# Moving the weight and bias loads to the sync engine's queue and placing the waits for them in the first layer-1 step

A Trainium2 kernel in raw Bass, reviewed for correctness before it was run.

## The reference

~~~python
import numpy as np
import jax
import jax.numpy as jnp
def _softmax(x, axis=-1):
    return jax.nn.softmax(x, axis=axis)
def _gelu(x):
    return jax.nn.gelu(x, approximate=True)
def _silu(x):
    return jax.nn.silu(x)
def _sigmoid(x):
    return jax.nn.sigmoid(x)
def _layernorm(x, axis=-1, eps=1e-05):
    m = jnp.mean(x, axis=axis, keepdims=True)
    v = jnp.var(x, axis=axis, keepdims=True)
    return (x - m) / jnp.sqrt(v + eps)
def _scatter_add(tgt, idx, src, axis=0):
    return tgt.at[idx].add(src)
def _segment_sum(src, seg, n):
    return jax.ops.segment_sum(src, seg, n)
kernel_name = 'mk_dlrm_tower_d1_rec_r8_143b3e'
def setup_inputs(seed: int=0):
    np.random.seed(seed)
    _w = jnp.asarray
    def _rec_inputs():
        import jax
        import jax.numpy as jnp
        _tk = jax.random.key(seed)
        ids = jnp.stack([jax.random.randint(jax.random.fold_in(_tk, 200 + f), (512,), 0, v, jnp.int32) for f, v in enumerate([125000, 1250, 1000, 12500, 1250, 12500, 1000, 12500, 1250, 12500, 1250, 12500, 1250, 1250, 1000, 1000, 1000, 12500, 1000, 1250, 12500, 1250, 12500, 1000, 1250, 1000])], axis=1)
        tbl_0 = 0.05 * jax.random.normal(jax.random.fold_in(_tk, 500 + 0), (125000, 128), jnp.float32)
        tbl_1 = 0.05 * jax.random.normal(jax.random.fold_in(_tk, 500 + 1), (1250, 128), jnp.float32)
        tbl_2 = 0.05 * jax.random.normal(jax.random.fold_in(_tk, 500 + 2), (1000, 128), jnp.float32)
        tbl_3 = 0.05 * jax.random.normal(jax.random.fold_in(_tk, 500 + 3), (12500, 128), jnp.float32)
        tbl_4 = 0.05 * jax.random.normal(jax.random.fold_in(_tk, 500 + 4), (1250, 128), jnp.float32)
        tbl_5 = 0.05 * jax.random.normal(jax.random.fold_in(_tk, 500 + 5), (12500, 128), jnp.float32)
        tbl_6 = 0.05 * jax.random.normal(jax.random.fold_in(_tk, 500 + 6), (1000, 128), jnp.float32)
        tbl_7 = 0.05 * jax.random.normal(jax.random.fold_in(_tk, 500 + 7), (12500, 128), jnp.float32)
        tbl_8 = 0.05 * jax.random.normal(jax.random.fold_in(_tk, 500 + 8), (1250, 128), jnp.float32)
        tbl_9 = 0.05 * jax.random.normal(jax.random.fold_in(_tk, 500 + 9), (12500, 128), jnp.float32)
        tbl_10 = 0.05 * jax.random.normal(jax.random.fold_in(_tk, 500 + 10), (1250, 128), jnp.float32)
        tbl_11 = 0.05 * jax.random.normal(jax.random.fold_in(_tk, 500 + 11), (12500, 128), jnp.float32)
        tbl_12 = 0.05 * jax.random.normal(jax.random.fold_in(_tk, 500 + 12), (1250, 128), jnp.float32)
        tbl_13 = 0.05 * jax.random.normal(jax.random.fold_in(_tk, 500 + 13), (1250, 128), jnp.float32)
        tbl_14 = 0.05 * jax.random.normal(jax.random.fold_in(_tk, 500 + 14), (1000, 128), jnp.float32)
        tbl_15 = 0.05 * jax.random.normal(jax.random.fold_in(_tk, 500 + 15), (1000, 128), jnp.float32)
        tbl_16 = 0.05 * jax.random.normal(jax.random.fold_in(_tk, 500 + 16), (1000, 128), jnp.float32)
        tbl_17 = 0.05 * jax.random.normal(jax.random.fold_in(_tk, 500 + 17), (12500, 128), jnp.float32)
        tbl_18 = 0.05 * jax.random.normal(jax.random.fold_in(_tk, 500 + 18), (1000, 128), jnp.float32)
        tbl_19 = 0.05 * jax.random.normal(jax.random.fold_in(_tk, 500 + 19), (1250, 128), jnp.float32)
        tbl_20 = 0.05 * jax.random.normal(jax.random.fold_in(_tk, 500 + 20), (12500, 128), jnp.float32)
        tbl_21 = 0.05 * jax.random.normal(jax.random.fold_in(_tk, 500 + 21), (1250, 128), jnp.float32)
        tbl_22 = 0.05 * jax.random.normal(jax.random.fold_in(_tk, 500 + 22), (12500, 128), jnp.float32)
        tbl_23 = 0.05 * jax.random.normal(jax.random.fold_in(_tk, 500 + 23), (1000, 128), jnp.float32)
        tbl_24 = 0.05 * jax.random.normal(jax.random.fold_in(_tk, 500 + 24), (1250, 128), jnp.float32)
        tbl_25 = 0.05 * jax.random.normal(jax.random.fold_in(_tk, 500 + 25), (1000, 128), jnp.float32)
        _rk = jax.random.fold_in(_tk, 7)
        r_bottom_output = -0.000520686 + 1.00062 * jax.random.normal(jax.random.fold_in(_rk, 101), (512, 128), jnp.float32)
        W_top1 = 0.0456912 * jax.random.normal(jax.random.fold_in(_tk, 801), (479, 512), jnp.float32)
        W_top2 = 0.0441942 * jax.random.normal(jax.random.fold_in(_tk, 802), (512, 256), jnp.float32)
        W_top3 = 0.0625 * jax.random.normal(jax.random.fold_in(_tk, 803), (256, 1), jnp.float32)
        b_top1 = jnp.zeros((512,), jnp.float32)
        b_top2 = jnp.zeros((256,), jnp.float32)
        return (r_bottom_output, ids, tbl_0, tbl_1, tbl_2, tbl_3, tbl_4, tbl_5, tbl_6, tbl_7, tbl_8, tbl_9, tbl_10, tbl_11, tbl_12, tbl_13, tbl_14, tbl_15, tbl_16, tbl_17, tbl_18, tbl_19, tbl_20, tbl_21, tbl_22, tbl_23, tbl_24, tbl_25, W_top1, b_top1, W_top2, b_top2, W_top3)
    r_bottom_output, ids, tbl_0, tbl_1, tbl_2, tbl_3, tbl_4, tbl_5, tbl_6, tbl_7, tbl_8, tbl_9, tbl_10, tbl_11, tbl_12, tbl_13, tbl_14, tbl_15, tbl_16, tbl_17, tbl_18, tbl_19, tbl_20, tbl_21, tbl_22, tbl_23, tbl_24, tbl_25, W_top1, b_top1, W_top2, b_top2, W_top3 = _rec_inputs()
    def _L0_rec_setup():
        import jax, jax.numpy as jnp
        import numpy as np
        NUM_FEATURES = 27
        _TRIU_I, _TRIU_J = np.triu_indices(NUM_FEATURES, k=1)
        key = jax.random.key(seed)
        k1, k2 = jax.random.split(key)
        bottom_output = jax.random.normal(k1, (2048, 128), dtype=jnp.float32)
        embeddings = jax.random.normal(k2, (2048, 26, 128), dtype=jnp.float32)
        return {'bottom_output': bottom_output, 'embeddings': embeddings}
    _L0_rec_all = _L0_rec_setup()
    _L0_rec_in = {k: v for k, v in _L0_rec_all.items() if k in ()}
    del _L0_rec_all
    return {'r_bottom_output': r_bottom_output, 'ids': ids, 'tbl_0': tbl_0, 'tbl_1': tbl_1, 'tbl_2': tbl_2, 'tbl_3': tbl_3, 'tbl_4': tbl_4, 'tbl_5': tbl_5, 'tbl_6': tbl_6, 'tbl_7': tbl_7, 'tbl_8': tbl_8, 'tbl_9': tbl_9, 'tbl_10': tbl_10, 'tbl_11': tbl_11, 'tbl_12': tbl_12, 'tbl_13': tbl_13, 'tbl_14': tbl_14, 'tbl_15': tbl_15, 'tbl_16': tbl_16, 'tbl_17': tbl_17, 'tbl_18': tbl_18, 'tbl_19': tbl_19, 'tbl_20': tbl_20, 'tbl_21': tbl_21, 'tbl_22': tbl_22, 'tbl_23': tbl_23, 'tbl_24': tbl_24, 'tbl_25': tbl_25, 'W_top1': W_top1, 'b_top1': b_top1, 'W_top2': W_top2, 'b_top2': b_top2, 'W_top3': W_top3}
def reference(r_bottom_output, ids, tbl_0, tbl_1, tbl_2, tbl_3, tbl_4, tbl_5, tbl_6, tbl_7, tbl_8, tbl_9, tbl_10, tbl_11, tbl_12, tbl_13, tbl_14, tbl_15, tbl_16, tbl_17, tbl_18, tbl_19, tbl_20, tbl_21, tbl_22, tbl_23, tbl_24, tbl_25, W_top1, b_top1, W_top2, b_top2, W_top3):
    import jax
    import jax.numpy as jnp
    def _L0_rec_ref(bottom_output, embeddings):
        import jax, jax.numpy as jnp
        import numpy as np
        NUM_FEATURES = 27
        _TRIU_I, _TRIU_J = np.triu_indices(NUM_FEATURES, k=1)
        all_emb = jnp.concatenate([bottom_output[:, None, :], embeddings], axis=1)
        gram = jnp.einsum('bfd,bgd->bfg', all_emb, all_emb)
        return gram[:, _TRIU_I, _TRIU_J]
    e = jnp.stack([tbl_0[ids[:, 0]], tbl_1[ids[:, 1]], tbl_2[ids[:, 2]], tbl_3[ids[:, 3]], tbl_4[ids[:, 4]], tbl_5[ids[:, 5]], tbl_6[ids[:, 6]], tbl_7[ids[:, 7]], tbl_8[ids[:, 8]], tbl_9[ids[:, 9]], tbl_10[ids[:, 10]], tbl_11[ids[:, 11]], tbl_12[ids[:, 12]], tbl_13[ids[:, 13]], tbl_14[ids[:, 14]], tbl_15[ids[:, 15]], tbl_16[ids[:, 16]], tbl_17[ids[:, 17]], tbl_18[ids[:, 18]], tbl_19[ids[:, 19]], tbl_20[ids[:, 20]], tbl_21[ids[:, 21]], tbl_22[ids[:, 22]], tbl_23[ids[:, 23]], tbl_24[ids[:, 24]], tbl_25[ids[:, 25]]], axis=1)
    z = _L0_rec_ref(r_bottom_output, e)
    z = z.reshape(z.shape[0], -1)
    h = jnp.concatenate([z, r_bottom_output], axis=1)
    h = jnp.maximum(h @ W_top1 + b_top1, 0.0)
    h = jnp.maximum(h @ W_top2 + b_top2, 0.0)
    y = h @ W_top3
    return y
_drawn_inputs = setup_inputs
def setup_inputs(seed=0):
    import zlib
    import numpy as np
    out = dict(_drawn_inputs(seed))
    spreads = {'b_top1': (0.0, 0.1), 'b_top2': (0.0, 0.1)}
    factors = {}
    for name, (base, spread) in spreads.items():
        noise = np.random.default_rng([zlib.crc32(name.encode()), seed]).standard_normal(out[name].shape)
        drawn = base * np.exp(spread * noise) if base else spread * noise
        out[name] = jnp.asarray(drawn.astype(out[name].dtype))
    for name, factor in factors.items():
        out[name] = (out[name] * factor).astype(out[name].dtype)
    return out
~~~

## The kernel before

This version passed the check below.

~~~python
from contextlib import ExitStack
import concourse.bass as bass
from concourse import mybir
F32 = mybir.dt.float32
F32R = mybir.dt.float32r
I32 = mybir.dt.int32
ACT = mybir.ActivationFunctionType
ALU = mybir.AluOpType
P = 128
D = 128
B = 512
TILES = B // P
F = 27
H1, H2 = 512, 256
TABLE_ROWS = [125000, 1250, 1000, 12500, 1250, 12500, 1000, 12500, 1250, 12500, 1250, 12500, 1250,
              1250, 1000, 1000, 1000, 12500, 1000, 1250, 12500, 1250, 12500, 1000, 1250, 1000]
ONE_HOT_GROUPS = [(2, 6), (14, 15), (16, 18), (23, 25)]
OH_P = 125
ONE_HOT = [f for group in ONE_HOT_GROUPS for f in group]
CHUNKS = [TABLE_ROWS[group[0]] // OH_P for group in ONE_HOT_GROUPS]
GROUPS = len(ONE_HOT_GROUPS)
MAX_CHUNKS = max(CHUNKS)
CHUNK_BASE = [sum(CHUNKS[:g]) for g in range(GROUPS + 1)]
MAX_COLS = max(len(group) * m * 128 for group, m in zip(ONE_HOT_GROUPS, CHUNKS))
PIECES = 2
WARM_UP = 16
OH_RING = 4
GATHERED = [f for f in range(F - 1) if f not in ONE_HOT]
N_GATHERED = len(GATHERED)
BATCHES = -(-N_GATHERED // 4)
BATCH_SLOTS = [range(N_GATHERED * n // BATCHES, N_GATHERED * (n + 1) // BATCHES) for n in range(BATCHES)]
SLOT_FEATURE = [f + 1 for f in GATHERED] + [f + 1 for f in ONE_HOT] + [0]
BOTTOM_SLOT = F - 1
SIDE = 4
SLOTS = 32
PER_BANK = 16
GRAM_BANKS = P // PER_BANK
GRAM_RING = 4
DUMPS = 2
K_STEPS = 14
F_PER_CHUNK = 9
Z_CHUNKS = 3
Z_FS = [9, 9, 8]
Z_ROWS = [n * K_STEPS for n in Z_FS]
def program(nc, ids_rows, ids_cols, tables, bottom_t, w1_pairs, w1_bottom, b1, w2, b2, w3, out):
    dump = nc.dram_tensor("gram_dump", (TILES, SLOTS, F, P), F32, kind="Internal").ap()
    ctx = ExitStack()
    with ctx:
        def sb(name, shape, dt=F32):
            return ctx.enter_context(nc.sbuf_tensor(name, shape, dt))
        def sem(name):
            return ctx.enter_context(nc.semaphore(name))
        ids_sb = sb("ids_sb", [P, TILES * len(GATHERED)], I32)
        rows_sb = sb("rows_sb", [P, 2, len(GATHERED), D])
        ident = sb("ident", [P, P])
        feat = sb("feat", [P, TILES, P, SLOTS])
        raw = sb("raw", [OH_P, 2, MAX_COLS])
        hi = sb("hi", [OH_P, 2, MAX_COLS], F32R)
        lo = sb("lo", [OH_P, 2, MAX_COLS], F32R)
        ids_bc = sb("ids_bc", [OH_P, len(ONE_HOT) * B], I32)
        row_no = {m: sb(f"row_no_{m}", [OH_P, m]) for m in sorted(set(CHUNKS))}
        one_hot = sb("one_hot", [OH_P, OH_RING, 2 * B], F32R)
        bottom_sb = sb("bottom_sb", [P, B])
        gram_sb = sb("gram_sb", [P, F, P])
        z = sb("z", [P, 2, Z_CHUNKS, P])
        w1p_sb = sb("w1p_sb", [P, Z_CHUNKS, H1])
        w1b_sb = sb("w1b_sb", [P, H1])
        w2_sb = sb("w2_sb", [P, H1 // P, H2])
        w3_sb = sb("w3_sb", [P, H2 // P])
        b1_sb = sb("b1_sb", [P, H1 // P])
        b2_sb = sb("b2_sb", [P, H2 // P])
        h1_sb = sb("h1_sb", [P, 2, H1 // P, P])
        h2_sb = sb("h2_sb", [P, 2, H2 // P, P])
        y_sb = sb("y_sb", [1, B])
        bank = [ctx.enter_context(nc.psum_tensor(f"bank{i}", [P, 512], F32)) for i in range(8)]
        oh_bank = [[bank[0], bank[1]], [bank[2], bank[3]]]
        gram_bank = bank[0:GRAM_RING]
        tr_bank = [bank[4], bank[5]]
        mlp_bank = [bank[6], bank[7]]
        y_ps = bank[6][0:1, 256:256 + P]
        s_ids = sem("s_ids")
        s_rows = [sem(f"s_rows{q}") for q in range(TILES * BATCHES)]
        s_raw = [[sem(f"s_raw{i}_{h}") for h in range(PIECES)] for i in range(2)]
        s_ids_bc = [sem(f"s_ids_bc{g}") for g in range(GROUPS)]
        s_weights = sem("s_weights")
        s_bottom = sem("s_bottom")
        s_row_no = sem("s_row_no")
        s_ident = sem("s_ident")
        s_pad = sem("s_pad")
        s_hi = sem("s_hi")
        s_lo = sem("s_lo")
        s_one_hot = sem("s_one_hot")
        s_one_hot_used = sem("s_one_hot_used")
        s_lookup = sem("s_lookup")
        s_bottom_in = sem("s_bottom_in")
        s_transposed = sem("s_transposed")
        s_batch_in = sem("s_batch_in")
        s_gram = sem("s_gram")
        s_gram_dve = sem("s_gram_dve")
        s_gram_act = sem("s_gram_act")
        s_dump = [sem(f"s_dump{t}") for t in range(TILES)]
        s_z = [sem(f"s_z{t}") for t in range(TILES)]
        s_l1 = sem("s_l1")
        s_h1_act = sem("s_h1_act")
        s_h1_dve = sem("s_h1_dve")
        s_l2 = sem("s_l2")
        s_h2_act = sem("s_h2_act")
        s_h2_dve = sem("s_h2_dve")
        s_l3 = sem("s_l3")
        s_y = sem("s_y")
        s_out = sem("s_out")
        block = ctx.enter_context(nc.Block())
        N_L1, N_L2 = H1 // P, H2 // P
        def unit_ps(n_units, n):
            half, nth = divmod(n, n_units // 2)
            return mlp_bank[half][:, nth * P:(nth + 1) * P]
        def piece(t, g, h):
            m, tabs = CHUNKS[g], len(ONE_HOT_GROUPS[g])
            a, b = m * h // PIECES, m * (h + 1) // PIECES
            return t[:, g % 2, 0:tabs * m * D].rearrange("p (e c) -> p e c", e=tabs)[:, :, a * D:b * D]
        def gram_block(u, j):
            src = gram_bank[u % GRAM_RING][j * SLOTS:(j + 1) * SLOTS, 0:SIDE * SIDE * F]
            src = src.rearrange("p (n k g) -> p k g n", n=SIDE, k=SIDE)[:, j, :, :]
            t, b = u // GRAM_BANKS, u % GRAM_BANKS * PER_BANK
            dst = gram_sb[t * SLOTS:(t + 1) * SLOTS, :, b:b + PER_BANK].rearrange("p g (n k) -> p k g n", k=SIDE)[:, j, :, :]
            return src, dst
        @block.sync
        def _(sp):
            sp.dma_start(ids_sb[:, :], ids_rows).then_inc(s_ids, 16)
            for g, group in enumerate(ONE_HOT_GROUPS):
                if g >= 2:
                    sp.wait_ge(s_lo, PIECES * (g - 1))
                m = CHUNKS[g]
                for h in range(PIECES):
                    for e, f in enumerate(group):
                        a, b = m * h // PIECES, m * (h + 1) // PIECES
                        src = tables[f].rearrange("(p c) d -> p c d", c=m)[:, a:b, :]
                        dst = piece(raw, g, h)[:, e, :].rearrange("p (c d) -> p c d", d=D)
                        sp.dma_start(dst, src).then_inc(s_raw[g % 2][h], 16)
            for t in range(TILES):
                for h in range(DUMPS):
                    fills = GRAM_BANKS * t + GRAM_BANKS * (h + 1) // DUMPS
                    sp.wait_ge(s_gram_dve, fills // 2)
                    sp.wait_ge(s_gram_act, fills // 2)
                    cols = slice(P * h // DUMPS, P * (h + 1) // DUMPS)
                    sp.dma_start(dump[t, :, :, cols], gram_sb[t * SLOTS:(t + 1) * SLOTS, :, cols]).then_inc(s_dump[t], 16)
                sp.wait_ge(s_dump[t], 16 * DUMPS)
                if t >= 2:
                    sp.wait_ge(s_l1, 2 * (t - 1))
                for c in range(Z_CHUNKS):
                    src = bass.AP(dump.tensor, t * SLOTS * F * P + c * F_PER_CHUNK * (F + 1) * P + P,
                                  [[(F + 1) * P, Z_FS[c]], [P, K_STEPS], [1, P]])
                    sp.dma_start(z[0:Z_ROWS[c], t % 2, c, :], src).then_inc(s_z[t], 16)
            sp.wait_ge(s_y, TILES)
            sp.dma_start(out.rearrange("(a b) n -> a (b n)", a=1), y_sb[:, :]).then_inc(s_out, 16)
            sp.wait_ge(s_out, 16)
        @block.gpsimd
        def _(pool):
            pool.memset(ident[:, :], 0.0).then_inc(s_ident, 1)
            for m in row_no:
                pool.iota(row_no[m][:, :], pattern=[[1, m]], base=0, channel_multiplier=m,
                          allow_small_or_imprecise_dtypes=True).then_inc(s_row_no, 1)
            pool.wait_ge(s_ident, 1)
            pool.affine_select(out=ident[:, :], in_=ident[:, :], compare_op=ALU.not_equal, fill=1.0,
                               base=0, pattern=[[-1, P]], channel_multiplier=1).then_inc(s_ident, 1)
            pool.wait_ge(s_ids, 16)
            for q in range(TILES * BATCHES):
                t, n = divmod(q, BATCHES)
                if t >= 2:
                    pool.wait_ge(s_transposed, q - 2 * BATCHES + 1)
                for s in BATCH_SLOTS[n]:
                    at = t * N_GATHERED + s
                    pool.indirect_dma_start(
                        out=rows_sb[:, t % 2, s, :], out_offset=None, in_=tables[GATHERED[s]][:, :],
                        in_offset=bass.IndirectOffsetOnAxis(ap=ids_sb[:, at:at + 1], axis=0),
                    ).then_inc(s_rows[q], 16)
        @block.tensor
        def _(pe):
            def lookup(g):
                if g >= 2:
                    pe.wait_ge(s_lookup, g - 1)
                m = CHUNKS[g]
                for c in range(m):
                    for h in range(PIECES):
                        if c == m * h // PIECES:
                            pe.wait_ge(s_lo, PIECES * g + h + 1)
                    pe.wait_ge(s_one_hot, CHUNK_BASE[g] + c + 1)
                    for e in range(len(ONE_HOT_GROUPS[g])):
                        col = (e * m + c) * D
                        for part in (hi, lo):
                            last = pe.matmul(oh_bank[g % 2][e][:, :], lhsT=part[:, g % 2, col:col + D],
                                             rhs=one_hot[:, (CHUNK_BASE[g] + c) % OH_RING, e * B:(e + 1) * B],
                                             start=(c == 0 and part is hi), stop=(c == m - 1 and part is lo))
                    last.then_inc(s_one_hot_used, 1)
            def transpose(q):
                t, n = divmod(q, BATCHES)
                pe.wait_ge(s_rows[q], 16 * len(BATCH_SLOTS[n]))
                if q >= 2:
                    pe.wait_ge(s_batch_in, q - 1)
                for k, s in enumerate(BATCH_SLOTS[n]):
                    last = pe.transpose(tr_bank[q % 2][:, k * P:(k + 1) * P], rows_sb[:, t % 2, s, :], ident[:, :])
                last.then_inc(s_transposed, 1)
            def gram(t):
                pe.wait_ge(s_batch_in, BATCHES * (t + 1))
                pe.wait_ge(s_lookup, GROUPS)
                pe.wait_ge(s_bottom_in, 1)
                pe.wait_ge(s_pad, 1)
                for u in range(GRAM_BANKS * t, GRAM_BANKS * (t + 1)):
                    if u >= GRAM_RING:
                        pe.wait_ge(s_gram_act if u % 2 else s_gram_dve, (u - GRAM_RING) // 2 + 1)
                    for n in range(SIDE):
                        at = u % GRAM_BANKS * PER_BANK + n * SIDE
                        samples = feat[:, t, at:at + SIDE, :].rearrange("p b f -> p (b f)")
                        last = pe.matmul(gram_bank[u % GRAM_RING][:, n * SIDE * F:(n + 1) * SIDE * F],
                                         lhsT=samples, rhs=feat[:, t, at:at + SIDE, 0:F], start=True, stop=True)
                    last.then_inc(s_gram, 1)
            def layer_1(t):
                if t == 0:
                    pe.wait_ge(s_weights, 16 * 6)
                    pe.wait_ge(s_bottom, 16)
                else:
                    pe.wait_ge(s_h2_dve, t)
                    pe.wait_ge(s_y, t)
                for n in range(N_L1):
                    pe.matmul(unit_ps(N_L1, n), lhsT=w1b_sb[:, n * P:(n + 1) * P],
                              rhs=bottom_sb[:, t * P:(t + 1) * P], start=(n % (N_L1 // 2) == 0), stop=False,
                              skip_group_check=True)
                pe.wait_ge(s_z[t], 16 * Z_CHUNKS)
                for n in range(N_L1):
                    for c in range(Z_CHUNKS):
                        k = Z_ROWS[c]
                        last = pe.matmul(unit_ps(N_L1, n), lhsT=w1p_sb[0:k, c, n * P:(n + 1) * P],
                                         rhs=z[0:k, t % 2, c, :], start=False, stop=(c == Z_CHUNKS - 1),
                                         skip_group_check=True)
                    if n % (N_L1 // 2) == N_L1 // 2 - 1:
                        last.then_inc(s_l1, 1)
            def layer_2(t):
                pe.wait_ge(s_h1_act, N_L1 // 2 * (t + 1))
                pe.wait_ge(s_h1_dve, N_L1 // 2 * (t + 1))
                for n in range(N_L2):
                    for k in range(N_L1):
                        last = pe.matmul(unit_ps(N_L2, n), lhsT=w2_sb[:, k, n * P:(n + 1) * P],
                                         rhs=h1_sb[:, t % 2, k, :], start=(k == 0), stop=(k == N_L1 - 1))
                    last.then_inc(s_l2, 1)
            def layer_3(t):
                pe.wait_ge(s_h2_act, t + 1)
                pe.matmul(y_ps, lhsT=w3_sb[:, 0:1], rhs=h2_sb[:, t % 2, 0, :], start=True, stop=False)
                pe.wait_ge(s_h2_dve, t + 1)
                pe.matmul(y_ps, lhsT=w3_sb[:, 1:2], rhs=h2_sb[:, t % 2, 1, :], start=False,
                          stop=True).then_inc(s_l3, 1)
            pe.wait_ge(s_ident, 2)
            for _ in range(WARM_UP):
                pe.matmul(gram_bank[3][:, 0:P], lhsT=ident[:, :], rhs=ident[:, :], start=True, stop=True)
            steps = {"lookup": lookup, "batch": transpose, "gram": gram, "layer 1": layer_1,
                     "layer 2": layer_2, "layer 3": layer_3}
            for step, n in PLAN:
                steps[step](n)
        @block.scalar
        def _(act):
            def split_hi(g):
                if g >= 2:
                    act.wait_ge(s_one_hot_used, CHUNK_BASE[g - 1])
                for h in range(PIECES):
                    act.wait_ge(s_raw[g % 2][h], 16 * sum(len(ONE_HOT_GROUPS[i]) for i in range(g % 2, g + 1, 2)))
                    act.activation(piece(hi, g, h), piece(raw, g, h), ACT.Copy).then_inc(s_hi, 1)
            def lookup_out(g):
                act.wait_ge(s_one_hot_used, CHUNK_BASE[g + 1])
                for e, f in enumerate(ONE_HOT_GROUPS[g]):
                    slot = N_GATHERED + ONE_HOT.index(f)
                    last = act.activation(feat[:, :, :, slot],
                                          oh_bank[g % 2][e][:, :].rearrange("p (t b) -> p t b", t=TILES), ACT.Copy)
                last.then_inc(s_lookup, 1)
            def batch_out(q):
                act.wait_ge(s_transposed, q + 1)
                t, n = divmod(q, BATCHES)
                slots = BATCH_SLOTS[n]
                dst = feat[:, t, :, slots[0]:slots[-1] + 1].rearrange("p b f -> p f b")
                src = tr_bank[q % 2][:, 0:len(slots) * P].rearrange("p (f b) -> p f b", b=P)
                act.activation(dst, src, ACT.Copy).then_inc(s_batch_in, 1)
            def gram_out(t):
                for u in range(GRAM_BANKS * t + 1, GRAM_BANKS * (t + 1), 2):
                    act.wait_ge(s_gram, u + 1)
                    for j in range(SIDE):
                        src, dst = gram_block(u, j)
                        last = act.activation(dst, src, ACT.Copy)
                    last.then_inc(s_gram_act, 1)
            def layer_1_out(t):
                act.wait_ge(s_l1, 2 * t + 1)
                for n in range(N_L1 // 2):
                    act.activation(h1_sb[:, t % 2, n, :], unit_ps(N_L1, n), ACT.Relu,
                                   bias=b1_sb[:, n:n + 1]).then_inc(s_h1_act, 1)
            def layer_2_out(t):
                act.wait_ge(s_l2, 2 * t + 1)
                act.activation(h2_sb[:, t % 2, 0, :], unit_ps(N_L2, 0), ACT.Relu,
                               bias=b2_sb[:, 0:1]).then_inc(s_h2_act, 1)
            def layer_3_out(t):
                act.wait_ge(s_l3, t + 1)
                act.activation(y_sb[:, t * P:(t + 1) * P], y_ps, ACT.Copy).then_inc(s_y, 1)
            def load_ids(g):
                first = ONE_HOT.index(ONE_HOT_GROUPS[g][0])
                cols = slice(first * B, (first + len(ONE_HOT_GROUPS[g])) * B)
                act.dma_start(ids_bc[:, cols], ids_cols[cols].partition_broadcast(OH_P)).then_inc(s_ids_bc[g], 16)
            load_ids(0)
            split_hi(0)
            load_ids(1)
            act.dma_start(bottom_sb[:, :], bottom_t).then_inc(s_bottom, 16)
            split_hi(1)
            act.wait_ge(s_bottom, 16)
            act.activation(feat[:, :, :, BOTTOM_SLOT],
                           bottom_sb[:, :].rearrange("p (t b) -> p t b", t=TILES), ACT.Copy).then_inc(s_bottom_in, 1)
            for g in range(2, GROUPS):
                load_ids(g)
            act.dma_start(w1p_sb[0:Z_ROWS[0], :, :], w1_pairs).then_inc(s_weights, 16)
            act.dma_start(w1b_sb[:, :], w1_bottom).then_inc(s_weights, 16)
            act.dma_start(w2_sb[:, :, :], w2).then_inc(s_weights, 16)
            act.dma_start(w3_sb[:, :], w3).then_inc(s_weights, 16)
            act.dma_start(b1_sb[:, :], b1).then_inc(s_weights, 16)
            act.dma_start(b2_sb[:, :], b2).then_inc(s_weights, 16)
            def lookup_out_and_split(g):
                lookup_out(g)
                if g + 2 < GROUPS:
                    split_hi(g + 2)
            act.wait_ge(s_weights, 16 * 6)
            steps = {"lookup": lookup_out_and_split, "batch": batch_out, "gram": gram_out, "layer 1": layer_1_out,
                     "layer 2": layer_2_out, "layer 3": layer_3_out}
            for step, n in PLAN:
                steps[step](n)
        @block.vector
        def _(dve):
            def split_lo(g, h):
                dve.wait_ge(s_hi, PIECES * g + h + 1)
                dve.tensor_tensor(piece(lo, g, h), piece(raw, g, h), piece(hi, g, h).bitcast(F32),
                                  ALU.subtract).then_inc(s_lo, 1)
            def make_one_hot(g, c):
                n = CHUNK_BASE[g] + c
                if c == 0:
                    dve.wait_ge(s_ids_bc[g], 16)
                if n >= OH_RING:
                    dve.wait_ge(s_one_hot_used, n - OH_RING + 1)
                first, cols = ONE_HOT.index(ONE_HOT_GROUPS[g][0]) * B, len(ONE_HOT_GROUPS[g]) * B
                dve.tensor_scalar(one_hot[:, n % OH_RING, 0:cols], ids_bc[:, first:first + cols],
                                  row_no[CHUNKS[g]][:, c:c + 1], None, ALU.is_equal).then_inc(s_one_hot, 1)
            def gram_out(t):
                for u in range(GRAM_BANKS * t, GRAM_BANKS * (t + 1), 2):
                    dve.wait_ge(s_gram, u + 1)
                    for j in range(SIDE):
                        src, dst = gram_block(u, j)
                        last = dve.tensor_copy(dst, src)
                    last.then_inc(s_gram_dve, 1)
            def layer_1_out(t):
                dve.wait_ge(s_l1, 2 * t + 2)
                for n in range(N_L1 // 2, N_L1):
                    dve.tensor_scalar(h1_sb[:, t % 2, n, :], unit_ps(N_L1, n), b1_sb[:, n:n + 1], 0.0,
                                      ALU.add, ALU.max).then_inc(s_h1_dve, 1)
            def layer_2_out(t):
                dve.wait_ge(s_l2, 2 * t + 2)
                dve.tensor_scalar(h2_sb[:, t % 2, 1, :], unit_ps(N_L2, 1), b2_sb[:, 1:2], 0.0,
                                  ALU.add, ALU.max).then_inc(s_h2_dve, 1)
            dve.memset(feat[:, :, :, F:SLOTS], 0.0).then_inc(s_pad, 1)
            dve.wait_ge(s_row_no, len(row_no))
            for g in range(GROUPS):
                for c in range(CHUNKS[g]):
                    make_one_hot(g, c)
                    if g == 0 and c in (1, 3):
                        split_lo(0, c // 2)
                    if g + 1 < GROUPS and c in (4, 6):
                        split_lo(g + 1, c // 2 - 2)
            dve.wait_ge(s_weights, 16 * 6)
            steps = {"gram": gram_out, "layer 1": layer_1_out, "layer 2": layer_2_out}
            for step, n in PLAN:
                if step in steps:
                    steps[step](n)
def plan():
    def batches(a, b):
        return [("batch", q) for q in range(a, b)]
    n = BATCHES
    return ([("lookup", 0)] + batches(0, 2) + [("lookup", 1)] + batches(2, 4) + [("lookup", 2)] + batches(4, 6)
            + [("lookup", 3)] + batches(6, 8) + [("gram", 0)] + batches(8, 9) + batches(9, 2 * n)
            + [("gram", 1), ("layer 1", 0)] + batches(2 * n, 2 * n + 1)
            + [("layer 2", 0)] + batches(2 * n + 1, 2 * n + 2) + [("layer 3", 0)] + batches(2 * n + 2, 3 * n)
            + [("layer 1", 1), ("gram", 2), ("layer 2", 1)] + batches(3 * n, 3 * n + 1) + [("layer 3", 1)]
            + batches(3 * n + 1, 4 * n)
            + [("gram", 3), ("layer 1", 2), ("layer 2", 2), ("layer 3", 2),
               ("layer 1", 3), ("layer 2", 3), ("layer 3", 3)])
PLAN = plan()
def pair_row(a, b):
    a, b = min(a, b), max(a, b)
    return a * F - a * (a + 1) // 2 + b - a - 1
def kernel(**inputs):
    import numpy as np
    import concourse.bacc as bacc
    from concourse.bass_utils import run_bass_kernel_spmd
    ids, w1 = np.asarray(inputs["ids"]), np.asarray(inputs["W_top1"])
    n_pairs = F * (F - 1) // 2
    w1_pairs = np.zeros((Z_ROWS[0], Z_CHUNKS, H1), w1.dtype)
    seen = set()
    for f in range(F - 1):
        for k in range(1, K_STEPS + 1):
            a, b = (f, f + k) if f + k < F else (f + 1, f + k - F)
            row = pair_row(SLOT_FEATURE[a], SLOT_FEATURE[b])
            if row not in seen:
                seen.add(row)
                w1_pairs[f % F_PER_CHUNK * K_STEPS + k - 1, f // F_PER_CHUNK] = w1[row]
    assert len(seen) == n_pairs
    def by_partition(x):
        x = np.asarray(x)
        return np.ascontiguousarray(x.reshape(x.shape[0] // P, P, -1).swapaxes(0, 1)).reshape(P, -1)
    arrays = {
        "ids_rows": by_partition(ids[:, GATHERED]),
        "ids_cols": np.ascontiguousarray(ids[:, ONE_HOT].T).reshape(-1),
        "bottom_t": np.ascontiguousarray(np.asarray(inputs["r_bottom_output"]).T),
        "w1_pairs": w1_pairs,
        "w1_bottom": np.ascontiguousarray(w1[n_pairs:]),
        "b1": by_partition(inputs["b_top1"]),
        "w2": by_partition(inputs["W_top2"]).reshape(P, H1 // P, H2),
        "b2": by_partition(inputs["b_top2"]),
        "w3": by_partition(inputs["W_top3"]),
    }
    for f in range(F - 1):
        arrays[f"tbl_{f}"] = np.ascontiguousarray(inputs[f"tbl_{f}"])
    nc = bacc.Bacc("TRN2", target_bir_lowering=False, num_devices=1)
    aps = {name: nc.dram_tensor(name, a.shape, mybir.dt.from_np(a.dtype), kind="ExternalInput").ap()
           for name, a in arrays.items()}
    out = nc.dram_tensor("y", (B, 1), F32, kind="ExternalOutput").ap()
    tables = [aps[f"tbl_{f}"] for f in range(F - 1)]
    program(nc, aps["ids_rows"], aps["ids_cols"], tables, aps["bottom_t"], aps["w1_pairs"], aps["w1_bottom"],
            aps["b1"], aps["w2"], aps["b2"], aps["w3"], out)
    return run_bass_kernel_spmd(nc, [arrays], core_ids=[0]).results[0]["y"]
~~~

## The change

The six weight and bias loads leave the scalar engine's instruction stream and are issued by the sync engine, after the one-hot table loads and before the gram dumps. The scalar and vector engines no longer wait for the weights before starting the plan. Each waits once, in its layer-1 output step for tile 0, just before its first use of a bias. Lookups, transposes and gram evacuation can then proceed while the weights are still arriving, and the table loads go ahead of the weights in the sync queue.

~~~diff
--- before.py
+++ after.py
@@ -136,8 +136,14 @@
                         a, b = m * h // PIECES, m * (h + 1) // PIECES
                         src = tables[f].rearrange("(p c) d -> p c d", c=m)[:, a:b, :]
                         dst = piece(raw, g, h)[:, e, :].rearrange("p (c d) -> p c d", d=D)
                         sp.dma_start(dst, src).then_inc(s_raw[g % 2][h], 16)
+            sp.dma_start(w1p_sb[0:Z_ROWS[0], :, :], w1_pairs).then_inc(s_weights, 16)
+            sp.dma_start(w1b_sb[:, :], w1_bottom).then_inc(s_weights, 16)
+            sp.dma_start(w2_sb[:, :, :], w2).then_inc(s_weights, 16)
+            sp.dma_start(w3_sb[:, :], w3).then_inc(s_weights, 16)
+            sp.dma_start(b1_sb[:, :], b1).then_inc(s_weights, 16)
+            sp.dma_start(b2_sb[:, :], b2).then_inc(s_weights, 16)
             for t in range(TILES):
                 for h in range(DUMPS):
                     fills = GRAM_BANKS * t + GRAM_BANKS * (h + 1) // DUMPS
                     sp.wait_ge(s_gram_dve, fills // 2)
@@ -284,8 +290,10 @@
                         src, dst = gram_block(u, j)
                         last = act.activation(dst, src, ACT.Copy)
                     last.then_inc(s_gram_act, 1)
             def layer_1_out(t):
+                if t == 0:
+                    act.wait_ge(s_weights, 16 * 6)
                 act.wait_ge(s_l1, 2 * t + 1)
                 for n in range(N_L1 // 2):
                     act.activation(h1_sb[:, t % 2, n, :], unit_ps(N_L1, n), ACT.Relu,
                                    bias=b1_sb[:, n:n + 1]).then_inc(s_h1_act, 1)
@@ -309,19 +317,12 @@
             act.activation(feat[:, :, :, BOTTOM_SLOT],
                            bottom_sb[:, :].rearrange("p (t b) -> p t b", t=TILES), ACT.Copy).then_inc(s_bottom_in, 1)
             for g in range(2, GROUPS):
                 load_ids(g)
-            act.dma_start(w1p_sb[0:Z_ROWS[0], :, :], w1_pairs).then_inc(s_weights, 16)
-            act.dma_start(w1b_sb[:, :], w1_bottom).then_inc(s_weights, 16)
-            act.dma_start(w2_sb[:, :, :], w2).then_inc(s_weights, 16)
-            act.dma_start(w3_sb[:, :], w3).then_inc(s_weights, 16)
-            act.dma_start(b1_sb[:, :], b1).then_inc(s_weights, 16)
-            act.dma_start(b2_sb[:, :], b2).then_inc(s_weights, 16)
             def lookup_out_and_split(g):
                 lookup_out(g)
                 if g + 2 < GROUPS:
                     split_hi(g + 2)
-            act.wait_ge(s_weights, 16 * 6)
             steps = {"lookup": lookup_out_and_split, "batch": batch_out, "gram": gram_out, "layer 1": layer_1_out,
                      "layer 2": layer_2_out, "layer 3": layer_3_out}
             for step, n in PLAN:
                 steps[step](n)
@@ -347,8 +348,10 @@
                         src, dst = gram_block(u, j)
                         last = dve.tensor_copy(dst, src)
                     last.then_inc(s_gram_dve, 1)
             def layer_1_out(t):
+                if t == 0:
+                    dve.wait_ge(s_weights, 16 * 6)
                 dve.wait_ge(s_l1, 2 * t + 2)
                 for n in range(N_L1 // 2, N_L1):
                     dve.tensor_scalar(h1_sb[:, t % 2, n, :], unit_ps(N_L1, n), b1_sb[:, n:n + 1], 0.0,
                                       ALU.add, ALU.max).then_inc(s_h1_dve, 1)
@@ -364,9 +367,8 @@
                     if g == 0 and c in (1, 3):
                         split_lo(0, c // 2)
                     if g + 1 < GROUPS and c in (4, 6):
                         split_lo(g + 1, c // 2 - 2)
-            dve.wait_ge(s_weights, 16 * 6)
             steps = {"gram": gram_out, "layer 1": layer_1_out, "layer 2": layer_2_out}
             for step, n in PLAN:
                 if step in steps:
                     steps[step](n)
~~~

## The check

The check is the build for the chip, then a run in the instruction-level simulator with its race detector on. The run must end, and the outputs must be finite and agree with the reference within bounds. The ways it can end:

A. it passes
B. a data race: two accesses to the same memory (SBUF, PSUM or DRAM) that nothing orders, a PSUM bank conflict among them
C. a semaphore race: a wait that different increments can meet, or an increment or clear that is not ordered with a wait and can change what the wait sees
D. deadlock or hang: instructions wait on each other for ever, whether the build finds the cycle, the simulator stops, or the run times out
E. NaN or inf turns up in an output or on the way
F. wrong values: finite, but they differ from the reference by more than the check allows
G. a read of memory that was never written or still holds another tile's data, or an access out of bounds
H. the build refuses the kernel: no space, an operand or instruction that the hardware rules do not allow, or a check of the builder such as low-precision accumulation
I. the chip stops the program with an error

## The review, before the run

**Who reads the moved buffers.** The six buffers are `w1p_sb`, `w1b_sb`, `w2_sb`, `w3_sb`, `b1_sb` and `b2_sb`. Each is written once, by one DMA, and is never reused.
- TensorE reads the four weight buffers. Its first read is in `layer_1(0)`, behind the unchanged `pe.wait_ge(s_weights, 16 * 6)`. `layer_2` and `layer_3` come later in PE program order.
- ScalarE reads `b1_sb` in `layer_1_out` and `b2_sb` in `layer_2_out`. `("layer 1", 0)` precedes every other layer step in `PLAN`, so the new wait under `if t == 0` covers both.
- VectorE has the same order and the same new wait.
- No `gram_out`, `batch_out`, `lookup_out` or `layer_3_out` touches these buffers.

**Counts.** Six DMAs at 16 each give 96, and all three waits ask for 96. The deleted ACT issues match the added SP issues one for one, so nothing is loaded twice and no smaller sum can meet the wait. Nothing else increments `s_weights`, and nothing clears it.

**Deadlock.** This deserves the most work, because SP is in order and the weights now sit behind two waits.
- All `CHUNKS` are 8. SP passes `sp.wait_ge(s_lo, PIECES * (g - 1))` at 2 for g=2 and at 4 for g=3.
- `s_lo` reaches 2 at DVE g=0, c=3, and 4 at g=0, c=6, through `split_lo(1, 1)`.
- That needs `s_hi` at 4, from `split_hi(0)` and `split_hi(1)`. Both run before ACT enters the plan and need only raw loads 0 and 1, which SP issues without waiting.
- It also needs ring space: `make_one_hot(0, 6)` waits for `s_one_hot_used` at 3. PE supplies that from lookup 0, whose chunks 0–3 need `s_lo` at 1 and whose chunks 4–7 need 2.
- None of these steps waits on `s_weights`, so the weight loads are issued during lookup 0. PE first needs them after gram 1.
- SP's dump waits come after the weight issues. So no cycle forms.

**Orderings that the removed waits might have supplied by accident.**
- DVE's first work after the deleted wait is `gram_out(0)`, which waits on `s_gram`. PE raises that only after `s_batch_in`, `s_lookup` at `GROUPS`, `s_bottom_in` and `s_pad`.
- ACT's first work is `lookup_out(0)`, which waits on `s_one_hot_used` at 8.
- Gram reuse of banks 0–3 after the lookups is held by `s_lookup`. Reuse within the ring is held by `s_gram_act` and `s_gram_dve`.
- `bottom_sb` keeps its own `s_bottom` waits on ACT and PE. Each `ids_bc` group keeps its own `s_ids_bc[g]`. Neither relied on the weight semaphore.

**Buffers in flight on SP.**
- `raw` halves are refilled only after `s_lo` shows that DVE has read them. `s_lo` follows `s_hi`, so ACT has read them too.
- `gram_sb` uses separate partitions per tile.
- `dump` is written and read per tile, with `s_dump[t]` at 32 between.
- `z[t % 2]` is refilled at t≥2 only after `s_l1` reaches 2(t−1).
- The weight DMAs touch none of these. The Trainium skill's DMA page says that sharing a queue does not order completions; nothing here relies on such an order.

**Shapes, dtypes and numerics.** The destinations and sources are copied unchanged: 126 rows into `w1p_sb`, and plain fp32 copies without a cast, which the sync engine may issue. `Z_ROWS` reads at most 126 partitions, so no unwritten row is read. The arithmetic and accumulation flags are untouched.

**Least trusted place.** The weight loads behind `sp.wait_ge(s_lo, 4)` deserve the least trust. The count above closes that suspicion: the wait is met during lookup 0. Later weights could cost time but cannot stop the run.

A 95%, B 1.5%, C 0.8%, D 1.2%, E 0.2%, F 0.5%, G 0.4%, H 0.3%, I 0.1%

Forecast: A

## The result

The version passed the check.

## Which parts matter

Each of these was run through the same check:

- the change without its part at lines 140 to 140 (from `for t in range(TILES):`) of the kernel before: deadlocked ("DeadlockException: Deadlock detected! / simulate(): machine quiescent with 5 timeline(s) still parked — deadlock: /   core 0 I-1054: parked on SemWait { wait: SyncWait { sync_type: semaphore, id: 129, ant_name: Some("s_weights"), wait_mode: sem_ge_imm, wait_value: Some(96), wait_reg: None }, receive_overhead_ns: 4 }")
- the change without its part at lines 288 to 288 (from `act.wait_ge(s_l1, 2 * t + 1)`) of the kernel before: passed the check
- the change without its part at lines 313 to 318 (from `act.dma_start(w1p_sb[0:Z_ROWS[0], :, :], w1_pairs).then_inc(s_weights,`) of the kernel before: failed with a data race ("RaceCondition: Single-core race (core 0) / WRITE(w1p_sb) without proper synchronization with prior op WRITE(w1p_sb) that updates s_weights to 16, but this WRITE only waited on s_weights >= 0. Both are SDMA packets (numbered per (queue, engine) ring, over the whole run, in the order their producers registered them): prior is packets on HWDGE queue of Activation (qActDynamicHW) engines 0,1,2,3,4,5,6,7,8,9,10,11,12,13 (#5 on engine 0); current is packets on HWDGE queue of SP (qSPDynamicHW) engines 0,1,2,3,4,5,6,7,8,9,10,11,12,13 (#17 on engine 0): different")

## Why

The change moves six loads between two in-order instruction streams. Three questions decide it: does every reader still follow the loads, is each load issued exactly once, and can SP reach them in time?

**Readers after loads.** The matmuls in `layer_1`, `layer_2` and `layer_3` read the four weight buffers. All of them follow `pe.wait_ge(s_weights, 16 * 6)` in `layer_1(0)`, which the change leaves alone. Six loads at 16 make 96, so the wait is met only when all six have finished.

The biases are read by ScalarE and VectorE. The run without the added ScalarE wait in `layer_1_out` passed, although the old ScalarE wait was gone as well, so the new line is not needed for the check. The reason lies in `act.wait_ge(s_l1, 2 * t + 1)`. PE increments `s_l1` only after its own wait for 96, so that order reaches ScalarE through PE. VectorE's `dve.wait_ge(s_l2, 2 * t + 2)` and `dve.wait_ge(s_l1, 2 * t + 2)` rest on PE in the same way, but leaving out its added wait was not run.

**Each load issued once.** The six ACT issues had to go when the SP issues came. With both kept, the run failed on `WRITE(w1p_sb)` against `WRITE(w1p_sb)`, one on ACT's queue and one on SP's. By count, that slip would also give `s_weights` twelve increments of 16, so 96 would no longer mean that one full set had landed.

With neither kept, the run deadlocked with a timeline parked on `s_weights` for the value 96. In that variant no line increments the semaphore, so there is no holder. The message does not name the engine parked there, nor what the other four timelines waited on.

**SP reaches the loads.** On SP the loads stand after the table loads and before the dump loop. The last wait ahead of them is `sp.wait_ge(s_lo, PIECES * (g - 1))`, which asks for 4 at g=3.
- DVE makes the fourth increment in its g=0 pass, at c=6, by `split_lo(1, 1)`.
- That needs `s_hi` at 4, from `split_hi(0)` and `split_hi(1)`, which ACT runs before its plan.
- It also follows `make_one_hot(0, 6)`, which waits for `s_one_hot_used` at 3. PE reaches 3 within lookup 0.

No step of this chain waits on the weights.

A placement after the whole tile loop would break it (not run). On SP, the tile-2 dump waits would stand before the loads. On PE, `("layer 1", 0)` stands before `("gram", 2)` in `PLAN`. SP would wait for the tile-2 evacuation, which needs PE's gram 2, while PE would wait in layer 1 for loads that SP had not issued.

**The removed early waits.** They guarded nothing else. The next steps on ACT and DVE wait on `s_one_hot_used` and `s_gram`, and `bottom_sb` and `ids_bc` have their own semaphores. By count, leaving the early waits in place would not have deadlocked either, since the chain above needs nothing from ACT's plan and nothing that DVE does after its one-hot loop (not run).

The evidence does not settle whether the move saves time: no timing is shown.

## On a chip

The simulator pass gives no chip run and no timing for the new queue order. The Trainium skill's DMA page says that only the full count shows a DMA's data has landed and that issuing from another engine still uses the same 16 DMA engines; the code waits for the full 96, but whether the table loads and dumps gain or lose on a chip rests on nothing shown.

## The review in hindsight

The forecast was right. The deciding step was the deadlock trace: "None of these steps waits on `s_weights`, so the weight loads are issued during lookup 0", reached by counting `s_lo` to 4 and `s_one_hot_used` to 3. The count places the last wait ahead of the loads within lookup 0; nothing holds lookup 0 until the loads themselves are issued. The statement that the "deleted ACT issues match the added SP issues one for one" also named the point on which two of the partial versions failed.

One thing was left unsaid. The review rested the bias reads on the new waits ("the new wait under `if t == 0` covers both"). That is true, but the run without the ScalarE wait shows that the order already came through PE's wait and `s_l1`. Following `s_l1` back to PE's `pe.wait_ge(s_weights, 16 * 6)` would have shown that ScalarE's line is a second guard, and it points the same way for VectorE's.

## What to carry to other kernels

When a load moves to another engine's stream, check that the old issue is gone and the new one present: here keeping both gave a write-against-write race, and keeping neither left a wait for 96 that nothing could meet. Then walk the new stream's earlier waits back to their sources and make sure that none depends on the moved load. Before calling a wait necessary, follow the consumer's other semaphores back, because one raised by an engine that has already waited may supply the order.
